# Split-precision "part" takes of rows 14 and 15: row-sum buffer narrowed, SBUF placement of `part_run` and `parts`, and the semaphore counts and waits that follow

A Trainium2 kernel in raw Bass, reviewed for correctness before it was run.

## The reference

~~~python
import numpy as np
import jax
import jax.numpy as jnp
def _softmax(x, axis=-1):
    return jax.nn.softmax(x, axis=axis)
def _gelu(x):
    return jax.nn.gelu(x, approximate=True)
def _silu(x):
    return jax.nn.silu(x)
def _sigmoid(x):
    return jax.nn.sigmoid(x)
def _layernorm(x, axis=-1, eps=1e-05):
    m = jnp.mean(x, axis=axis, keepdims=True)
    v = jnp.var(x, axis=axis, keepdims=True)
    return (x - m) / jnp.sqrt(v + eps)
def _scatter_add(tgt, idx, src, axis=0):
    return tgt.at[idx].add(src)
def _segment_sum(src, seg, n):
    return jax.ops.segment_sum(src, seg, n)
kernel_name = 'mk_adj_resnorm_d2_adj_r2_c3e8ef'
def setup_inputs(seed: int=0):
    np.random.seed(seed)
    _w = jnp.asarray
    def _rec_inputs():
        import jax
        import jax.numpy as jnp
        _gk = jax.random.key(seed)
        x = -0.000929 + 1 * jax.random.normal(jax.random.fold_in(_gk, 1), (8192, 128), jnp.float32)
        _a = jax.random.bernoulli(jax.random.fold_in(_gk, 2), 0.000244141, (8192, 8192))
        _a = jnp.logical_or(_a, jnp.swapaxes(_a, -1, -2))
        _a = jnp.logical_or(_a, jnp.eye(8192, dtype=bool))
        _af = _a.astype(jnp.float32)
        _af = _af * jax.random.uniform(jax.random.fold_in(_gk, 3), (8192, 8192), jnp.float32, 0.05, 1)
        adj = _af
        return (x, adj)
    x, adj = _rec_inputs()
    def _L0_gnn_setup():
        import jax, jax.numpy as jnp
        import numpy as np
        OVERFLOW_MARGIN = 1e-08
        N, D, OUT = (4096, 128, 128)
        key = jax.random.key(seed)
        k1, k2, k3 = jax.random.split(key, 3)
        values = jax.random.normal(k1, (N, D), dtype=jnp.float32)
        adjacency = jax.random.uniform(k2, (N, N), dtype=jnp.float32)
        W = jax.random.normal(k3, (D, OUT), dtype=jnp.float32) * 0.05
        b = jnp.zeros((OUT,), dtype=jnp.float32)
        return {'values': values, 'adjacency': adjacency, 'W': W, 'b': b}
    _L0_gnn_all = _L0_gnn_setup()
    _L0_gnn_in = {k: v for k, v in _L0_gnn_all.items() if k in ('W', 'b')}
    del _L0_gnn_all
    def _L1_gnn_setup():
        import jax, jax.numpy as jnp
        import numpy as np
        N = 8192
        C = 128
        F = 128
        key = jax.random.key(seed)
        k1, k2, k3, k4 = jax.random.split(key, 4)
        X = jax.random.normal(k1, (N, C), dtype=jnp.float32)
        adj = jax.random.uniform(k2, (N, N), dtype=jnp.float32)
        W = jax.random.normal(k3, (C, F), dtype=jnp.float32) * 0.05
        b = jax.random.normal(k4, (F,), dtype=jnp.float32) * 0.05
        return {'X': X, 'adj': adj, 'W': W, 'b': b}
    _L1_gnn_all = _L1_gnn_setup()
    _L1_gnn_in = {k: v for k, v in _L1_gnn_all.items() if k in ('W', 'b')}
    del _L1_gnn_all
    return {'x': x, 'adj': adj, 'L0_gnn_W': _L0_gnn_in['W'], 'L0_gnn_b': _L0_gnn_in['b'], 'L1_gnn_W': _L1_gnn_in['W'], 'L1_gnn_b': _L1_gnn_in['b']}
def reference(x, adj, L0_gnn_W, L0_gnn_b, L1_gnn_W, L1_gnn_b):
    import jax
    import jax.numpy as jnp
    def _L0_gnn_ref(values, adjacency, W, b):
        import jax, jax.numpy as jnp
        import numpy as np
        OVERFLOW_MARGIN = 1e-08
        N, D, OUT = (4096, 128, 128)
        fc_sc = values @ W + b
        d = jnp.sum(adjacency, axis=1)
        d_inv_sqrt = 1.0 / (jnp.sqrt(d) + OVERFLOW_MARGIN)
        laplacian = adjacency * d_inv_sqrt[:, None] * d_inv_sqrt[None, :]
        return laplacian @ fc_sc
    def _L1_gnn_ref(X, adj, W, b):
        import jax, jax.numpy as jnp
        import numpy as np
        N = 8192
        C = 128
        F = 128
        adj_hat = adj + jnp.eye(adj.shape[0], dtype=adj.dtype)
        d_inv_sqrt = 1.0 / jnp.sqrt(jnp.sum(adj_hat, axis=1))
        adj_norm = adj_hat * d_inv_sqrt[:, None] * d_inv_sqrt[None, :]
        out = adj_norm @ (X @ W) + b
        return jax.nn.relu(out)
    x = _layernorm(x + _L0_gnn_ref(x, adj, L0_gnn_W, L0_gnn_b), axis=-1)
    x = _layernorm(x + _L1_gnn_ref(x, adj, L1_gnn_W, L1_gnn_b), axis=-1)
    return x
_drawn_inputs = setup_inputs
def setup_inputs(seed=0):
    import zlib
    import numpy as np
    out = dict(_drawn_inputs(seed))
    spreads = {'L0_gnn_b': (0.0, 0.1)}
    factors = {}
    for name, (base, spread) in spreads.items():
        noise = np.random.default_rng([zlib.crc32(name.encode()), seed]).standard_normal(out[name].shape)
        drawn = base * np.exp(spread * noise) if base else spread * noise
        out[name] = jnp.asarray(drawn.astype(out[name].dtype))
    for name, factor in factors.items():
        out[name] = (out[name] * factor).astype(out[name].dtype)
    return out
~~~

## The kernel before

This version read memory that it had not written, or went out of bounds:

~~~text
RuntimeError: Attempt to read data for sbuf tensor x_t_72 (id: 29) accessed memory that's potentially conflicting with
  - part_run_92 (line 364, 
~~~

Parts that the change does not touch are left out, as marked.

~~~python
from contextlib import ExitStack
import concourse.bass as bass
from concourse import mybir
P = 128
N = 8192
T = 512
Q = T // P
NB = N // T
TILE = Q * T
HALF = TILE // 2
HQ = Q // 2
NEAR = [3, 3, 3, 3, 3, 3, 3, 2, 2, 1, 3, 3, 1, 4, 2, 6]
FAR_PARTS = 4
OWN_SLOTS = 3
H_SLOTS, LENT1_SLOTS = 4, 14
SHORT_HELD = (5, 9, 10, 11, 12, 13)
LENT3_SLOTS = 6
RING = 4
MORE = 2
AHEAD = {1: 0, 2: 1, 3: 2}
BANKS = 6
PART_ROWS = (14, 15)
PART_COLUMNS = range(6, 10)
PART_AFTER = {14: 4.0, 15: 7.0}
PART_FIRST = 0.5
PART_SPLIT, PART_CAST, PART_LOW, PART_SUM, PART_TURN = 3, 4, 2, 3, 2
W = P + 1
SPILLED, NAT_AT = 9, 7
NAT_BYTES = 16384
PANEL_TAIL = 3
FOLDED, SCALED, NEAR_EVERY, FLUSH_LAG = 2.0, 4.0, 1.2, 0.8
SPLIT_LAG = 2
SPLIT_EARLY = 2
PREPARE = 3
LASTING = 15
OWN_LATER, OWN_CORNER = 1, 2
TURN_EVERY, TURN1_LAG, FEATURES1_LAG = 2, 3, 1
ROWS3 = [r for k in range(NB // 2) for r in (NB - 1 - k, k)]
ALU = mybir.AluOpType
ACT = mybir.ActivationFunctionType
AX = mybir.AxisListType
# ... lines 42 to 78 left out
class Plan:
    def __init__(self):
# ... lines 81 to 180 left out
        for u in self.native_takes:
            banks = range(BANKS - len(PART_ROWS) if u < clear else BANKS)
            for half in range(2):
# ... lines 184 to 186 left out
                self.last_visit[b] = len(self.visit_bank) - 1
        for i in PART_ROWS:
            self.pe_before.setdefault(self.parts_of[i][-1] + PART_TURN, []).append(("turn_parts", i))
        lo_order = []
        for u, (n, i, j, layers) in enumerate(self.takes):
# ... lines 192 to 229 left out
        for u, (n, _, _, _) in enumerate(self.takes):
            sweep = self.loads[n][0]
            ring = [(0, b) for b in range(RING)] + ([(sweep, b) for b in range(MORE)] if sweep == 3 or u <= last_late0 else [])
            for half in range(2):
# ... lines 234 to 240 left out
                where[b] = 2 * u + half
        self.landings, seen = [], [0] * len(holds)
        self.summed, self.far_summed, total, far_total = [], [], 0, 0
        for n, (sweep, i, j) in enumerate(self.loads):
# ... lines 245 to 261 left out
        for u in self.native_takes:
            dve.append((lo_key(u, 0), "flush", u))
        for u in self.part_takes:
            n = self.takes[u][0]
            act.append(((max(order[u - PART_CAST], n + 0.1), 0.5, u, 0), "part_high", u))
            dve.append((max(lo_key(u - PART_SUM, 0)[:2], (n + 0.1, 0)) + (u - PART_SUM, 0.3), "part_sum", u))
            dve.append((max(lo_key(u - PART_LOW, 0)[:2], (n + 0.1, 0)) + (u - PART_LOW, 0.5), "part_low", u))
        for j in PART_COLUMNS:
            k = self.parts_in[j][0] - PART_SPLIT
            act.append(((order[k], 0.1, k, 0), "part_split_high", j))
            dve.append((lo_key(k, 0)[:2] + (k, 0.2), "part_split_low", j))
        for i in PART_ROWS:
            k = self.parts_of[i][-1]
            act.append(((order[k + 1], 0.6, 0, 0), "empty_parts", i))
            dve.append((lo_key(k + PART_TURN, 0)[:2] + (k + PART_TURN, -1), "add_parts", i))
# ... lines 277 to 354 left out
):
    plan = Plan()
    loads, takes, end = plan.loads, plan.takes, plan.end
    SLOTS = OWN_SLOTS + LENT1_SLOTS + LENT3_SLOTS
    with ExitStack() as ctx:
        def sem(name):
            return ctx.enter_context(nc.semaphore(name))
# ... lines 362 to 380 left out
        nat_last = at(feat1_at, "nat_last", [P, (NB - SPILLED) * Q, W])
        ring_at = take_bytes(2 * RING * HALF * 4)
        high_ring = {0: at(ring_at, "high0", [P, RING, HALF], F32R)}
        low_ring = {0: at(ring_at + RING * HALF * 4, "low0", [P, RING, HALF], F32R)}
        own_at = take_bytes(OWN_SLOTS * TILE * 4)
        own = at(own_at, "own", [P, OWN_SLOTS, TILE])
# ... lines 387 to 392 left out
        offset = feat0_at + LENT3_SLOTS * TILE * 4
        high_ring[2] = at(high0_at, "high2", [P, MORE, HALF], F32R)
        low_ring[2] = at(feat0_at, "low2", [P, MORE, HALF], F32R)
        high_ring[3] = at(offset, "high3", [P, MORE, HALF], F32R)
        low_ring[3] = at(offset + MORE * HALF * 4, "low3", [P, MORE, HALF], F32R)
        stage_at_byte = take_bytes(2 * T * 4)
        stage = at(stage_at_byte, "stage", [P, 2, T])
        o = at(stage_at_byte, "o", [P, 2, Q, P])
        scratch = take_bytes(8 * T * 4 + 64)
        run = at(scratch, "run", [P, TILE])
        rowsum = at(scratch + 16 * T, "rowsum", [P, T])
        x_t = at(scratch + 20 * T, "x_t", [P, 2, T])
        biased = at(scratch + 28 * T, "biased", [P, Q, P])
        x_in = at(scratch, "x_in", [P, 2, Q, P])
        nat_in = at(scratch + 8 * T, "nat_in", [P, 2, Q, W])
        sums_in = at(scratch + 8 * T, "sums_in", [P, 2, T])
        rest = scratch + 16 * T + 64
        h = at(rest, "h", [P, Q, P])
        x1 = at(rest + 4 * T, "x1", [P, Q, P])
        z = at(rest + 4 * T, "z", [P, Q, P])
        x1_t = at(rest + 8 * T, "x1_t", [P, T])
        late_t = at(rest + 12 * T, "late_t", [P, T])
        y_t = at(rest + 8 * T, "y_t", [P, 2, T])
        w_sb = put("w_sb", [P, P])
        b_sb = put("b_sb", [P, P])
        ident = put("ident", [P, P])
        own_sum_at, own_in_at = take_bytes(2 * T * 4), take_bytes(2 * T * 4)
        own_sum = at(own_sum_at, "own_sum", [P, 2, Q, P])
        own_in = at(own_in_at, "own_in", [P, 2, Q, P])
        part_f_high = at(own_sum_at, "part_f_high", [P, Q, P], F32R)
        part_f_low = at(own_sum_at + 4 * T, "part_f_low", [P, Q, P], F32R)
        part_high1_at = take_bytes(HALF * 4)
        part_high = [at(own_in_at, "part_high0", [P, HALF], F32R), at(part_high1_at, "part_high1", [P, HALF], F32R)]
        part_run = at(rest, "part_run", [P, len(PART_ROWS), HALF])
        parts = at(stage_at_byte, "parts", [P, len(PART_ROWS), T])
        ones = put("ones", [P, 1])
        scale = put("scale", [P, NB, 2, Q])
        far_parts = put("far_parts", [P, NB, Q, FAR_PARTS])
        far = put("far", [P, Q])
        deg = put("deg", [P, 2, Q])
        root = put("root", [P, 2, Q])
        half = put("half", [P, 2, Q])
        minus_half = put("minus_half", [P, Q])
        inv = put("inv", [P, 2, Q])
        margin = put("margin", [P, 2, Q])
        stats = at(part_high1_at + 0, "stats", [P, Q, 6])
        moments = at(part_high1_at + 128, "moments", [P, Q, 2])
        var = at(part_high1_at + 256, "var", [P, Q])
        rstd = at(part_high1_at + 384, "rstd", [P, Q])
        shift = at(part_high1_at + 512, "shift", [P, Q])
        def raw(n):
            s = plan.slot[n]
            if s < OWN_SLOTS:
                return own[:, s, :]
            s -= OWN_SLOTS
            if s < LENT1_SLOTS:
                return lent1_h[:, s, :] if s < H_SLOTS else lent1[:, s - H_SLOTS, :]
            return lent3[:, s - LENT1_SLOTS, :]
        def raw_low(n):
            s = plan.slot[n]
            if s < OWN_SLOTS:
                return own_r[:, s, :]
            s -= OWN_SLOTS
            return lent1_h_r[:, s, :] if s < H_SLOTS else lent1_r[:, s - H_SLOTS, :]
        def nat(i):
# ... lines 458 to 466 left out
        acc = [ctx.enter_context(nc.psum_tensor(f"acc{b}", [P, T], F32)) for b in range(BANKS)]
        turned = ctx.enter_context(nc.psum_tensor("turned", [P, T], F32))
        mixed = ctx.enter_context(nc.psum_tensor("mixed", [P, T], F32))
# ... lines 470 to 481 left out
        low_ready = sem("low_ready")
        halves_used = sem("halves_used")
        tile_summed = sem("tile_summed")
        far_summed = sem("far_summed")
# ... lines 486 to 499 left out
        part_low_ready = sem("part_low_ready")
        part_summed = sem("part_summed")
        part_f_high_ready = sem("part_f_high_ready")
        part_f_ready = sem("part_f_ready")
# ... lines 504 to 548 left out
        def _(sp):
            sp.dma_start(w_sb[:, :], w0).then_inc(const_landed, 16)
            sp.dma_start(b_sb[:, :], b0.partition_broadcast(P)).then_inc(const_landed, 16)
            for n, (sweep, i, j) in enumerate(loads):
                if n in plan.phase_start:
                    k = plan.phase_start.index(n)
                    if k >= 2:
                        sp.wait_ge(mixed0_done, k - 1)
                    sp.dma_start(x_t[:, k % 2, :], x_cols[:, k * T:(k + 1) * T]).then_inc(x_t_landed[k % 2], 16)
                m = plan.held_before[n]
                if m is not None:
                    if loads[m][0] == 0:
                        sp.wait_ge(far_summed, plan.far_summed[m])
                    elif loads[m][0] == 1:
                        if loads[m][2] >= loads[m][1]:
                            sp.wait_ge(tile_summed, plan.summed[m])
                        sp.wait_ge(halves_used, 2 * plan.take_of[m] + 2)
                    else:
                        sp.wait_ge(low_ready, 2 * (plan.take_of[m] - plan.natives) + 2)
                elif plan.slot[n] >= OWN_SLOTS + LENT1_SLOTS:
                    sp.wait_ge(halves_used, 2 * plan.lent_again + 2)
                source = adj_far[plan.far_summed[n] - 1] if sweep == 0 else adj_tiles[i, j]
                sp.dma_start(raw(n), source).then_inc(tile_landed[plan.slot[n]], 16)
        @block.gpsimd
        def _(pool):
# ... lines 574 to 629 left out
                        stored(i)
                        if m >= 2:
                            pool.wait_ge(y_t_ready, m - 1)
                        pool.dma_start(sums_in[:, r, :], sums_rows[i]).then_inc(x_landed[r], 16)
                elif kind == "store_out":
                    r = third[i] % 2
                    pool.wait_ge(out_ready, third[i] + 1)
                    pool.dma_start(out[i], o[:, r]).then_inc(out_stored[r], 16)
            for r in range(2):
                pool.wait_ge(out_stored[r], 16 * (NB // 2))
        @block.tensor
        def _(pe):
            for u in range(end + 1):
                for kind, i in plan.pe_before.get(u, []):
                    if kind == "features0":
                        if i == 0:
                            pe.wait_ge(const_landed, 32)
                        else:
                            pe.wait_ge(mixed0_used, i)
                        pe.wait_ge(x_t_landed[i % 2], 16 * (i // 2 + 1))
                        for q in range(Q):
                            mm = nc.tensor.matmul(mixed_q[:, q, :], x_t[:, i % 2, q * P:(q + 1) * P], w_sb[:, :],
                                                  start=True, stop=True)
                        mm.then_inc(mixed0_done, 1)
                    elif kind == "degree":
                        if i == 0:
                            pe.wait_ge(consts_ready, 1)
                        pe.wait_ge(row_folded, i + 1)
                        pieces = [rowsum[:, :]]
                        if i in PART_ROWS:
                            pe.wait_ge(part_summed, 2 * plan.part_at[plan.parts_of[i][-1]] + 2)
                            pieces += [part_run[:, PART_ROWS.index(i), k * T:(k + 1) * T] for k in range(2)]
                        for q in range(Q):
                            for k, piece in enumerate(pieces):
                                mm = nc.tensor.matmul(turned[:, q:q + 1], piece[:, q * P:(q + 1) * P], ones[:, :],
                                                      start=(k == 0), stop=(k == len(pieces) - 1))
                        mm.then_inc(degree_done, 1)
                    elif kind == "turn_parts":
                        m = plan.part_ended.index(i)
                        pe.wait_ge(ident_ready, 1)
                        pe.wait_ge(parts_copied, m + 1)
                        for q in range(Q):
                            mm = nc.tensor.transpose(acc[plan.part_bank[i]][:, q * P:(q + 1) * P],
                                                     parts[:, m, q * P:(q + 1) * P], ident[:, :])
                        mm.then_inc(parts_turned, 1)
                    elif kind == "turn0":
                        pe.wait_ge(x1_t_ready, up(i))
                        pe.wait_ge(sums0_ready, late[i] + 1)
                        for q in range(Q):
                            mm = nc.tensor.transpose(turned_q[:, q, :], late_t[:, q * P:(q + 1) * P], ident[:, :])
                        mm.then_inc(turn0_done, 1)
                    elif kind == "turn1":
                        if i == NB - 1:
                            pe.wait_ge(ident_ready, 1)
                            pe.wait_ge(deg_ready, NB)
                        else:
                            pe.wait_ge(x1_t_ready, up(i))
                        pe.wait_ge(x1_ready, up(i) + 1)
                        for q in range(Q):
                            mm = nc.tensor.transpose(turned_q[:, q, :], x1[:, q, :], ident[:, :])
                        mm.then_inc(turn1_done, 1)
                    elif kind == "features1":
# ... lines 692 to 714 left out
                if u < plan.natives:
                    if u in plan.part_at:
                        m = plan.part_at[u]
                        bank = acc[plan.part_bank[i]][:, :]
                        first, last = plan.parts_of[i][0], plan.parts_of[i][-1]
                        pe.wait_ge(part_f_ready, PART_COLUMNS.index(j) + 1)
                        for half in range(2):
                            a_high, a_low = part_high[half], raw_low(n)[:, half * HALF:(half + 1) * HALF]
                            pe.wait_ge(part_low_ready, 2 * m + half + 1)
                            for c in range(HQ):
                                q = half * HQ + c
                                chunk = slice(c * T, (c + 1) * T)
                                nc.tensor.matmul(bank, part_f_high[:, q, :], a_high[:, chunk], start=(u == first and q == 0),
                                                 stop=False)
                                nc.tensor.matmul(bank, part_f_high[:, q, :], a_low[:, chunk], start=False, stop=False)
                                mm = nc.tensor.matmul(bank, part_f_low[:, q, :], a_high[:, chunk], start=False,
                                                      stop=(u == last and q == Q - 1))
                            mm.then_inc(halves_used, 1)
                        continue
                    pe.wait_ge(feat0_ready, j + 1)
                    pe.wait_ge(tile_landed[plan.slot[n]], 16 * plan.landings[n])
                    for half in range(2):
# ... lines 737 to 740 left out
                        elif plan.visit_bank[v] in plan.part_bank.values():
                            pe.wait_ge(parts_added, len(PART_ROWS))
                        for c in range(HQ):
                            rows = slice((half * HQ + c) * P, (half * HQ + c + 1) * P)
                            for q in range(Q):
                                mm = nc.tensor.matmul(bank[:, c * W:(c + 1) * W], raw(n)[:, q * T:(q + 1) * T][:, rows],
                                                      feat0[:, j * Q + q, :], start=(q == 0), stop=(q == Q - 1))
                        mm.then_inc(halves_used, 1)
                    continue
                for layer in layers:
                    g = plan.group[u][layer]
                    if u == plan.first[g]:
                        if plan.bank_turn[g] > 0:
                            pe.wait_ge(bank_emptied[plan.bank[g]], plan.bank_turn[g])
                        else:
                            pe.wait_ge(parts_added, len(PART_ROWS))
                            if plan.bank[g] in plan.last_visit:
                                pe.wait_ge(visit_flushed, plan.last_visit[plan.bank[g]] + 1)
                    if layer == 0:
                        pe.wait_ge(split_ready, plan.splits.index(j) + 1)
                    else:
                        pe.wait_ge(feat1_ready, up(j) + 1)
                for half in range(2):
                    a_high, a_low = high(2 * u + half), low(2 * u + half)
                    pe.wait_ge(low_ready, 2 * (u - plan.natives) + half + 1)
                    for layer in layers:
                        g = plan.group[u][layer]
                        for c in range(HQ):
# ... lines 769 to 771 left out
                            bank = acc[plan.bank[g]][:, :]
                            nc.tensor.matmul(bank, f_high, a_high[:, chunk], start=(u == plan.first[g] and q == 0), stop=False)
                            nc.tensor.matmul(bank, f_high, a_low[:, chunk], start=False, stop=False)
                            mm = nc.tensor.matmul(bank, f_low, a_high[:, chunk], start=False,
                                                  stop=(u == plan.last[g] and q == Q - 1))
                    mm.then_inc(halves_used, 1)
        @block.scalar
        def _(act):
            for kind, i in plan.act:
                if kind == "high":
# ... lines 782 to 786 left out
                    for half in range(2):
                        m = 2 * i + half
                        act.wait_ge(halves_used, plan.half_before[m] + 1)
                        nc.scalar.copy(high(m), raw(n)[:, half * HALF:(half + 1) * HALF])\
                            .then_inc(high_ready, 1)
                elif kind == "far":
                    act.wait_ge(tile_landed[plan.slot[i]], 16 * plan.landings[i])
                    if plan.far_summed[i] == 1:
                        act.wait_ge(consts_ready, 1)
                    _, r, t = loads[i]
                    for q, k, first, past in far_pieces(r, t):
                        piece = raw(i)[:, first:past]
                        ins = nc.scalar.activation(piece, piece, ACT.Copy, accum_out=far_parts[:, r, q, k:k + 1])
                    ins.then_inc(far_summed, 1)
                elif kind == "part_high":
                    n, m = takes[i][0], plan.part_at[i]
                    act.wait_ge(tile_landed[plan.slot[n]], 16 * plan.landings[n])
                    for half in range(2):
                        if m > 0:
                            act.wait_ge(halves_used, 2 * plan.part_takes[m - 1] + half + 1)
                        nc.scalar.copy(part_high[half][:, :], raw(n)[:, half * HALF:(half + 1) * HALF])\
                            .then_inc(part_high_ready, 1)
                elif kind == "part_split_high":
                    k = PART_COLUMNS.index(i)
                    if k > 0:
                        act.wait_ge(halves_used, 2 * plan.parts_in[PART_COLUMNS[k - 1]][-1] + 2)
                    act.wait_ge(feat0_ready, i + 1)
                    nc.scalar.copy(part_f_high[:, :, :], feat0[:, i * Q:(i + 1) * Q, :P]).then_inc(part_f_high_ready, 1)
                elif kind == "empty_parts":
                    m = plan.part_ended.index(i)
                    act.wait_ge(halves_used, 2 * plan.parts_of[i][-1] + 2)
                    nc.scalar.copy(parts[:, m, :], acc[plan.part_bank[i]][:, :]).then_inc(parts_copied, 1)
                elif kind == "split_high":
                    if i == plan.splits[0]:
                        act.wait_ge(halves_used, 2 * plan.natives)
                        act.wait_ge(tile_summed, plan.summed[-1])
                        act.wait_ge(far_summed, plan.far_summed[-1])
                    nc.scalar.copy(feat_high[0][:, i * Q:(i + 1) * Q, :], feat0[:, i * Q:(i + 1) * Q, :P])\
                        .then_inc(split_high_ready, 1)
                elif kind == "empty_right1":
                    g = ("right1", i)
                    b, m = plan.bank[g], stage_at[(kind, i)]
                    act.wait_ge(halves_used, 2 * plan.last[g] + 2)
                    if m >= 2:
                        act.wait_ge(sums_stored[m % 2], 16 * (m // 2))
                    nc.scalar.copy(stage[:, m % 2, :], acc[b][:, :]).then_inc(bank_emptied[b], 1)
                    act.wait_ge(bank_emptied[b], plan.bank_turn[g] + 1)
                    act.sem_inc(staged, 1)
                elif kind == "empty_late0":
                    g = ("late0", i)
                    b = plan.bank[g]
                    act.wait_ge(halves_used, 2 * plan.last[g] + 2)
                    if late[i] == 0:
                        act.wait_ge(scale_ready, NB)
                    else:
                        act.wait_ge(turn0_done, late[i])
                    nc.scalar.copy(late_t[:, :], acc[b][:, :]).then_inc(bank_emptied[b], 1)
                    act.wait_ge(bank_emptied[b], plan.bank_turn[g] + 1)
                    act.sem_inc(sums0_ready, 1)
                elif kind == "make_out":
                    m = third[i]
# ... lines 848 to 850 left out
                    else:
                        for r in range(2):
                            act.wait_ge(sums_stored[r], 16 * len([k for k in stage_at.values() if k % 2 == r]))
                    for q in range(Q):
                        ins = nc.scalar.activation(o[:, m % 2, q, :], h[:, q, :], ACT.Identity, bias=shift[:, q:q + 1],
# ... lines 856 to 860 left out
                elif kind == "features1_high":
                    act.wait_ge(mixed1_done, up(i) + 1)
                    if plan.feature_clear[i] > 0:
                        act.wait_ge(halves_used, plan.feature_clear[i])
                    for q in range(Q):
                        ins = nc.scalar.activation(feat_high[1][:, i * Q + q, :], mixed_q[:, q, :], ACT.Copy,
# ... lines 867 to 869 left out
        def _(dve):
# ... lines 871 to 880 left out
            def moments_of_h():
# ... lines 882 to 886 left out
                then(ins)
                nc.vector.tensor_scalar(var[:, :], moments[:, :, 1], 1e-5, None, ALU.add).then_inc(var_ready, 1)
            def normalise(m, dst, done):
                dve.wait_ge(rstd_ready, m + 1)
# ... lines 891 to 895 left out
            for kind, i in plan.dve:
                if kind == "low":
                    n = takes[i][0]
                    for half in range(2):
                        m = 2 * i + half
                        dve.wait_ge(high_ready, m - 2 * plan.natives + 1)
                        nc.vector.tensor_tensor(low(m), raw(n)[:, half * HALF:(half + 1) * HALF],
                                                high(m).bitcast(F32), ALU.subtract).then_inc(low_ready, 1)
                elif kind == "sum":
                    held_back.append(i)
                    if len(held_back) == 2:
                        if loads[i][1] > 0:
                            dve.wait_ge(row_folded, loads[i][1])
                        for n in held_back:
                            dve.wait_ge(tile_landed[plan.slot[n]], 16 * plan.landings[n])
                        nc.vector.tensor_tensor(run[:, :], raw(held_back[0]), raw(i), ALU.add).then_inc(tile_summed, 1)
                    elif len(held_back) > 2:
                        dve.wait_ge(tile_landed[plan.slot[i]], 16 * plan.landings[i])
                        dve.wait_ge(tile_summed, plan.summed[i] - 1)
                        nc.vector.tensor_tensor(run[:, :], run[:, :], raw(i), ALU.add).then_inc(tile_summed, 1)
                elif kind == "fold":
                    n = held_back[-1]
                    whole = run[:, :]
                    if len(held_back) == 1:
                        dve.wait_ge(tile_landed[plan.slot[n]], 16 * plan.landings[n])
                        dve.wait_ge(row_folded, i)
                        whole = raw(n)
                    else:
                        dve.wait_ge(tile_summed, plan.summed[n])
                    then(nc.vector.tensor_tensor(run[:, :HALF], whole[:, :HALF], whole[:, HALF:], ALU.add))
                    if len(held_back) == 1:
                        dve.sem_inc(tile_summed, 1)
                    held_back.clear()
                    if i > 0:
                        dve.wait_ge(degree_done, i)
                    nc.vector.tensor_tensor(rowsum[:, :], run[:, :T], run[:, T:HALF], ALU.add).then_inc(row_folded, 1)
                elif kind == "part_sum":
                    n, m = takes[i][0], plan.part_at[i]
                    r = takes[i][1]
                    run_of = part_run[:, PART_ROWS.index(r), :]
                    dve.wait_ge(tile_landed[plan.slot[n]], 16 * plan.landings[n])
                    if i == plan.parts_of[r][0]:
                        nc.vector.tensor_tensor(run_of, raw(n)[:, :HALF], raw(n)[:, HALF:], ALU.add).then_inc(part_summed, 2)
                    else:
                        for half in range(2):
                            dve.wait_ge(part_summed, 2 * m + half)
                            nc.vector.tensor_tensor(run_of, run_of, raw(n)[:, half * HALF:(half + 1) * HALF], ALU.add)\
                                .then_inc(part_summed, 1)
                elif kind == "part_low":
                    n, m = takes[i][0], plan.part_at[i]
                    dve.wait_ge(part_summed, 2 * m + 2)
                    for half in range(2):
                        part = slice(half * HALF, (half + 1) * HALF)
                        dve.wait_ge(part_high_ready, 2 * m + half + 1)
                        nc.vector.tensor_tensor(raw_low(n)[:, part], raw(n)[:, part], part_high[half][:, :].bitcast(F32),
                                                ALU.subtract).then_inc(part_low_ready, 1)
                elif kind == "part_split_low":
                    dve.wait_ge(part_f_high_ready, PART_COLUMNS.index(i) + 1)
                    nc.vector.tensor_tensor(part_f_low[:, :, :], feat0[:, i * Q:(i + 1) * Q, :P],
                                            part_f_high[:, :, :].bitcast(F32), ALU.subtract).then_inc(part_f_ready, 1)
                elif kind == "add_parts":
                    m = plan.part_ended.index(i)
                    dve.wait_ge(parts_turned, m + 1)
                    dve.wait_ge(visit_flushed, flushed(max(u for u in plan.row_takes[i] if u < plan.parts_of[i][-1] + PART_TURN)))
                    nc.vector.tensor_tensor(nat(i)[:, :, :P], nat(i)[:, :, :P],
                                            acc[plan.part_bank[i]][:, :].rearrange("p (q f) -> p q f", q=Q), ALU.add)\
                        .then_inc(parts_added, 1)
                elif kind == "flush":
                    _, r, j, _ = takes[i]
                    before = [u for u in plan.row_takes[r] if u < i]
                    for half in range(2):
                        v = 2 * plan.native_at[i] + half
                        summed = acc[plan.visit_bank[v]][:, :HQ * W].rearrange("p (c f) -> p c f", c=HQ)
                        part = nat(r)[:, half * HQ:(half + 1) * HQ, :]
                        dve.wait_ge(halves_used, 2 * i + half + 1)
                        if r in PART_ROWS and i >= plan.parts_of[r][-1] + PART_TURN:
                            dve.wait_ge(parts_added, plan.part_ended.index(r) + 1)
                        if before:
                            dve.wait_ge(visit_flushed, 2 * plan.native_at[before[-1]] + half + 1)
                            ins = nc.vector.tensor_tensor(part, part, summed, ALU.add)
                        else:
                            ins = nc.vector.tensor_copy(part, summed)
                        ins.then_inc(visit_flushed, 1)
                elif kind == "take_degree":
# ... lines 980 to 983 left out
                    dve.wait_ge(far_summed, plan.far_summed[plan.row_end[i]])
                    then(nc.vector.tensor_reduce(far[:, :], far_parts[:, i, :, :], AX.X, ALU.add))
                    if i > 0:
                        dve.wait_ge(visit_flushed, flushed(plan.left_takes[i][-1]))
                        then(nc.vector.tensor_tensor(far[:, :], far[:, :], nat(i)[:, :, P], ALU.add))
                    nc.vector.tensor_tensor(deg[:, 0, :], turned[:, 0:Q], far[:, :], ALU.add)
                    nc.vector.scalar_tensor_tensor(out=deg[:, 1, :], in0=turned[:, 0:Q], scalar=1.0, in1=far[:, :],
                                                   op0=ALU.add, op1=ALU.add).then_inc(deg_ready, 1)
                elif kind == "make_scale":
                    dve.wait_ge(mixed0_done, i + 1)
                    if i > 0:
                        dve.wait_ge(feat0_ready, i)
                    for q in range(Q):
                        ins = nc.vector.tensor_tensor(biased[:, q, :], mixed_q[:, q, :], b_sb[:, :], ALU.add)
                    ins.then_inc(mixed0_used, 1)
                    dve.wait_ge(root_ready, i + 1)
                    then(nc.vector.tensor_tensor(inv[:, :, :], root[:, :, :], margin[:, :, :], ALU.add))
                    nc.vector.reciprocal(scale[:, i, :, :], inv[:, :, :]).then_inc(scale_ready, 1)
                elif kind == "features0":
# ... lines 1003 to 1010 left out
                elif kind == "split_low":
                    k = plan.splits.index(i)
                    dve.wait_ge(split_high_ready, k + 1)
                    rows = slice(i * Q, (i + 1) * Q)
                    nc.vector.tensor_tensor(feat_low[0][:, rows, :], feat0[:, rows, :P],
                                            feat_high[0][:, rows, :].bitcast(F32), ALU.subtract).then_inc(split_ready, 1)
                elif kind == "prepare":
# ... lines 1018 to 1022 left out
                    for q in range(Q):
                        ins = nc.vector.scalar_tensor_tensor(
                            out=x_in[:, r, q, :], in0=early_sums[:, q, :P], scalar=scale[:, i, 0, q:q + 1],
                            in1=x_in[:, r, q, :], op0=ALU.mult, op1=ALU.add)
                    ins.then_inc(prepared, 1)
                elif kind == "add_x":
# ... lines 1029 to 1037 left out
                    for q in range(Q):
                        ins = nc.vector.scalar_tensor_tensor(
                            out=h[:, q, :], in0=turned_q[:, q, :] if i in late else nat(i)[:, q, :P],
                            scalar=scale[:, i, 0, q:q + 1], in1=x_in[:, r, q, :], op0=ALU.mult, op1=ALU.add)
                    ins.then_inc(h_ready, 1)
                    dve.wait_ge(h_ready, up(i) + 1)
# ... lines 1044 to 1056 left out
                elif kind == "empty_left1":
                    g = ("left1", i)
                    b, m, (r, loaded) = plan.bank[g], third[i], ring_of_x1(i)
                    dve.wait_ge(halves_used, 2 * plan.last[g] + 2)
                    if m >= 2:
                        dve.wait_ge(turn_out_done, m - 1)
                    if i == NB - 1:
                        ins = nc.vector.tensor_copy(y_t[:, r, :], acc[b][:, :])
                    else:
                        dve.wait_ge(x_landed[r], loaded)
                        ins = nc.vector.tensor_tensor(y_t[:, r, :], acc[b][:, :], sums_in[:, r, :], ALU.add)
                    ins.then_inc(bank_emptied[b], 1)
                    dve.wait_ge(bank_emptied[b], plan.bank_turn[g] + 1)
                    dve.sem_inc(y_t_ready, 1)
                elif kind == "add_own":
# ... lines 1072 to 1077 left out
                    then(nc.vector.tensor_tensor(own_sum[:, r], feat_high[1][:, rows, :].bitcast(F32),
                                                 feat_low[1][:, rows, :].bitcast(F32), ALU.add))
                    for q in range(Q):
                        ins = nc.vector.scalar_tensor_tensor(
                            out=own_sum[:, r, q, :], in0=own_sum[:, r, q, :], scalar=scale[:, i, 1, q:q + 1],
                            in1=b_sb[:, :], op0=ALU.mult, op1=ALU.add)
                    ins.then_inc(own_added, 1)
                elif kind == "add_x1":
# ... lines 1086 to 1093 left out
                    for q in range(Q):
                        ins = nc.vector.scalar_tensor_tensor(
                            out=z[:, q, :], in0=turned_q[:, q, :], scalar=scale[:, i, 1, q:q + 1],
                            in1=own_in[:, r, q, :], op0=ALU.mult, op1=ALU.add)
                    ins.then_inc(z_ready, 1)
                    dve.wait_ge(z_ready, 2 * m + 1)
                    dve.wait_ge(x_landed[r], loaded)
                    nc.vector.scalar_tensor_tensor(out=h[:, :, :], in0=z[:, :, :], scalar=0.0,
                                                   in1=x_in[:, r], op0=ALU.max, op1=ALU.add).then_inc(z_ready, 1)
                    dve.wait_ge(z_ready, 2 * m + 2)
                    moments_of_h()
# ... lines 1105 to 1110 left out
def kernel(x, adj, L0_gnn_W, L0_gnn_b, L1_gnn_W, L1_gnn_b):
# ... lines 1112 to 1129 left out
    args = [nc.dram_tensor(name, a.shape, F32, kind="ExternalInput").ap() for name, a in arrays.items()]
    args.append(nc.dram_tensor("out_rows", (NB, P, Q, P), F32, kind="ExternalOutput").ap())
    args.append(nc.dram_tensor("x1_rows", (NB, P, Q, P), F32, kind="Internal").ap())
    args.append(nc.dram_tensor("sums_rows", (NB, P, T), F32, kind="Internal").ap())
    args.append(nc.dram_tensor("nat_rows", (SPILLED, P, Q, W), F32, kind="Internal").ap())
    args.append(nc.dram_tensor("own_rows", (NB, P, Q, P), F32, kind="Internal").ap())
# ... lines 1136 to 1140 left out
~~~

## The change

The change removes the overlap between the part rows' running sum and the live scratch buffers `rowsum`, `x_t` and `biased`. `part_run` is folded over all four chunks to T columns per row, so it fits in the `stage` bytes, which are idle until layer 1. `parts` moves to the `own_sum` bytes, on top of `part_f_high` and `part_f_low`, and its copy out of PSUM now waits until the last part take has read those operands. Each part take now counts Q on `part_summed`, and the degree matmul adds one piece instead of two.

~~~diff
--- before.py
+++ after.py
@@ -422,10 +422,10 @@
         part_f_high = at(own_sum_at, "part_f_high", [P, Q, P], F32R)
         part_f_low = at(own_sum_at + 4 * T, "part_f_low", [P, Q, P], F32R)
         part_high1_at = take_bytes(HALF * 4)
         part_high = [at(own_in_at, "part_high0", [P, HALF], F32R), at(part_high1_at, "part_high1", [P, HALF], F32R)]
-        part_run = at(rest, "part_run", [P, len(PART_ROWS), HALF])
-        parts = at(stage_at_byte, "parts", [P, len(PART_ROWS), T])
+        part_run = at(stage_at_byte, "part_run", [P, len(PART_ROWS), T])
+        parts = at(own_sum_at, "parts", [P, len(PART_ROWS), T])
         ones = put("ones", [P, 1])
         scale = put("scale", [P, NB, 2, Q])
         far_parts = put("far_parts", [P, NB, Q, FAR_PARTS])
         far = put("far", [P, Q])
@@ -656,10 +656,10 @@
                             pe.wait_ge(consts_ready, 1)
                         pe.wait_ge(row_folded, i + 1)
                         pieces = [rowsum[:, :]]
                         if i in PART_ROWS:
-                            pe.wait_ge(part_summed, 2 * plan.part_at[plan.parts_of[i][-1]] + 2)
-                            pieces += [part_run[:, PART_ROWS.index(i), k * T:(k + 1) * T] for k in range(2)]
+                            pe.wait_ge(part_summed, Q * plan.part_at[plan.parts_of[i][-1]] + Q)
+                            pieces.append(part_run[:, PART_ROWS.index(i), :])
                         for q in range(Q):
                             for k, piece in enumerate(pieces):
                                 mm = nc.tensor.matmul(turned[:, q:q + 1], piece[:, q * P:(q + 1) * P], ones[:, :],
                                                       start=(k == 0), stop=(k == len(pieces) - 1))
@@ -813,9 +813,9 @@
                     act.wait_ge(feat0_ready, i + 1)
                     nc.scalar.copy(part_f_high[:, :, :], feat0[:, i * Q:(i + 1) * Q, :P]).then_inc(part_f_high_ready, 1)
                 elif kind == "empty_parts":
                     m = plan.part_ended.index(i)
-                    act.wait_ge(halves_used, 2 * plan.parts_of[i][-1] + 2)
+                    act.wait_ge(halves_used, 2 * plan.part_takes[-1] + 2)
                     nc.scalar.copy(parts[:, m, :], acc[plan.part_bank[i]][:, :]).then_inc(parts_copied, 1)
                 elif kind == "split_high":
                     if i == plan.splits[0]:
                         act.wait_ge(halves_used, 2 * plan.natives)
@@ -933,18 +933,18 @@
                     n, m = takes[i][0], plan.part_at[i]
                     r = takes[i][1]
                     run_of = part_run[:, PART_ROWS.index(r), :]
                     dve.wait_ge(tile_landed[plan.slot[n]], 16 * plan.landings[n])
-                    if i == plan.parts_of[r][0]:
-                        nc.vector.tensor_tensor(run_of, raw(n)[:, :HALF], raw(n)[:, HALF:], ALU.add).then_inc(part_summed, 2)
-                    else:
-                        for half in range(2):
-                            dve.wait_ge(part_summed, 2 * m + half)
-                            nc.vector.tensor_tensor(run_of, run_of, raw(n)[:, half * HALF:(half + 1) * HALF], ALU.add)\
-                                .then_inc(part_summed, 1)
+                    first = i == plan.parts_of[r][0]
+                    if first:
+                        nc.vector.tensor_tensor(run_of, raw(n)[:, :T], raw(n)[:, T:2 * T], ALU.add).then_inc(part_summed, 2)
+                    for q in range(2 if first else 0, Q):
+                        dve.wait_ge(part_summed, Q * m + q)
+                        nc.vector.tensor_tensor(run_of, run_of, raw(n)[:, q * T:(q + 1) * T], ALU.add)\
+                            .then_inc(part_summed, 1)
                 elif kind == "part_low":
                     n, m = takes[i][0], plan.part_at[i]
-                    dve.wait_ge(part_summed, 2 * m + 2)
+                    dve.wait_ge(part_summed, Q * m + Q)
                     for half in range(2):
                         part = slice(half * HALF, (half + 1) * HALF)
                         dve.wait_ge(part_high_ready, 2 * m + half + 1)
                         nc.vector.tensor_tensor(raw_low(n)[:, part], raw(n)[:, part], part_high[half][:, :].bitcast(F32),
~~~

## The check

The check is the build for the chip, then a run in the instruction-level simulator with its race detector on. The run must end, and the outputs must be finite and agree with the reference within bounds. The ways it can end:

A. it passes
B. a data race: two accesses to the same memory (SBUF, PSUM or DRAM) that nothing orders, a PSUM bank conflict among them
C. a semaphore race: a wait that different increments can meet, or an increment or clear that is not ordered with a wait and can change what the wait sees
D. deadlock or hang: instructions wait on each other for ever, whether the build finds the cycle, the simulator stops, or the run times out
E. NaN or inf turns up in an output or on the way
F. wrong values: finite, but they differ from the reference by more than the check allows
G. a read of memory that was never written or still holds another tile's data, or an access out of bounds
H. the build refuses the kernel: no space, an operand or instruction that the hardware rules do not allow, or a check of the builder such as low-precision accumulation
I. the chip stops the program with an error

## The review, before the run

**Space and aliasing of `part_run`.** It is now 2·512·4 = 4096 bytes, exactly `take_bytes(2 * T * 4)`. The old placement covered scratch bytes 16T+64 to 32T+64, over `x_t` at 20T to 28T; that conflict is gone. The other tenants of these bytes are `stage` and `o`. `stage` is first written by `empty_right1`, whose takes need `feat1_ready`. That follows `turn1`, where PE does `pe.wait_ge(deg_ready, NB)`, so both part-row degree reads have finished. Safe.

**`part_summed` counts.** A first take adds 2+1+1 and any other take 1+1+1+1, so every take adds Q = 4. In-loop waits are `Q * m + q`: 4m+2 and 4m+3 for a first take, 4m to 4m+3 otherwise. Each value needs all earlier DVE increments, so no other increment can satisfy it early. `part_low` and `degree` wait for 4m+4. The in-place adds have the same-engine wait that the Trainium skill's "VectorE: DVE Perf Modes" page requires. Safe.

**Sum and degree values.** Four chunks of T are added, then contracted with `ones`; this equals the old two pieces. In `turned`, each q finishes its two matmuls before the next `start`. Clearing the bank's written bits without clearing data (the Trainium skill's "PSUM — Partial Sum Buffer" page) therefore loses nothing. Numerics are otherwise unchanged.

**`parts` over `part_f_high`/`part_f_low`.** Sizes match: 2048 + 2048 bytes. The last readers of `part_f_*` are the matmuls of the last part take. `act.wait_ge(halves_used, 2 * plan.part_takes[-1] + 2)` orders the overwrite after them, and transitively after the DVE write of `part_f_low`. `own_sum` proper is used only after layer-1 features exist. There is no race or stale read here.

**What that wait does to progress: the least trusted place.** The copy for each row used to wait for that row's own last take. It now waits for the last part take of both rows. The PE side did not move: `self.pe_before.setdefault(self.parts_of[i][-1] + PART_TURN, []).append(("turn_parts", i))`, with `PART_TURN` = 2.

Call the last takes of the earlier-ending and later-ending rows k and k'. Before take k+2, PE executes `turn_parts` and stops at `pe.wait_ge(parts_copied, m + 1)` with m = 0. `parts_copied` reaches 1 only after ACT sees `halves_used >= 2k'+2`. PE supplies that only by finishing take k'.

- If k' = k+1, take k' is already issued and the chain completes.
- If k' >= k+2, PE waits for ACT and ACT waits for a take that PE has not reached. No third engine can break this cycle.

The building of `takes` is not shown, so the spacing must be inferred. `part_split_high` waits for `parts_in[PART_COLUMNS[k - 1]][-1]`, which forces the two rows to interleave by column; the final two part takes are therefore the two rows in column 9. `PART_AFTER = {14: 4.0, 15: 7.0}` appears to set them about three positions apart, with 4.0 equal to `SCALED`.

The single pair of `part_high` buffers and the offsets `PART_CAST` 4, `PART_SUM` 3 and `PART_LOW` 2 also suit spaced part takes. Adjacent ones would stall PE on cast and subtraction. With k' = k+3, PE stops before take k+2 having supplied only 2k+4 increments, while ACT wants 2k+8. If k' lay more than five takes away, ACT's own `part_high` for k' would also sit behind the blocked copy.

**Remaining doubt.** If only loads without takes fall between the two, k' = k+1 and this passes. The rest of the part path (`add_parts`, and bank reuse after `parts_added`) may also be untested, since the previous run stopped early. Its waits read consistently.

Chances: A 0.20, B 0.05, C 0.01, D 0.61, E 0.01, F 0.04, G 0.06, H 0.02, I 0.00.

Forecast: D

## The result

The version deadlocked.

~~~text
DeadlockException: Deadlock detected!
simulate(): machine quiescent with 14 timeline(s) still parked — deadlock:
  core 0 I-10831: parked on SemWait { wait: SyncWait { sync_type: semaphore, id: 140, ant_name: Some("halves_used"), wait_mode: sem_ge_imm, wait_value: Some(278), wait_reg: None }, receive_overhead_ns: 8 }
  core 0 I-10833: parked on DeviceAcquire { device: Engine { engine: Activation, component: WAIT_STAGE }, role: OTHER, parts: DeviceParts { mask: 65535, mode: 0 } }
  core 0 I-1245: parked on SemWait { wait: SyncWait { sync_type: semaphore, id: 170, ant_name: Some("visit_flushed"), wait_mode: sem_ge_imm, wait_value: Some(264), wait_reg: None }, receive_overhead_ns: 8 }
  core 0 I-13775: parked on SemWait { wait: SyncWait { sync_type: semaphore, id: 163, ant_name: Some("parts_turned"), wait_mode: sem_ge_imm, wait_value: Some(1), wait_reg: None }, receive_overhead_ns: 11 }
  core 0 I-4369: parked on DeviceAcquire { device: Engine { engine: PE, component: WAIT_STAGE }, role: OTHER, parts: DeviceParts { mask: 65535, mode: 0 } }
  core 0 I-4369: parked on SemWait { wait: SyncWait { sync_type: semaphore, id: 162, ant_name: Some("parts_copied"), wait_mode: sem_ge_imm, wait_value: Some(1), wait_reg: None }, receive_overhead_ns: 29 }
  core 0 I-4370: parked on DeviceAcquire { device: Engine { engine: PE, component: WAIT_STAGE }, role: OTHER, parts: DeviceParts { mask: 65535, mode: 0 } }
  core 0 I-4371: parked on DeviceAcquire { device: Engine { engine: PE, component: WAIT_STAGE }, role: OTHER, parts: DeviceParts { mask: 65535, mode: 0 } }
  core 0 I-4372: parked on DeviceAcquire { device: Engine { engine: PE, component: WAIT_STAGE }, role: OTHER, parts: DeviceParts { mask: 65535, mode: 0 } }
  core 0 I-4375: parked on DeviceAcquire { device: Engine { engine: PE, component: WAIT_STAGE }, role: OTHER, parts: DeviceParts { mask: 65535, mode: 0 } }
  core 0 I-608: parked on SemWait { wait: SyncWait { sync_type: semaphore, id: 140, ant_name: Some("halves_used"), wait_mode: sem_ge_imm, wait_value: Some(266), wait_reg: None }, receive_overhead_ns: 0 }
  Core 0: PE waits for ACT, ACT waits for PE.
  Core 0: PE is stuck at I-4369 (Matmult, kernel.py:672): parts_copied (Sem162) is 0 and must be >= 1. ACT I-10831 (TensorCopy, kernel.py:818) would add 1, but ACT is stuck at it; 1 more instruction would add to it.
  Core 0: ACT is stuck at I-10831 (TensorCopy, kernel.py:818): halves_used (Sem140) is 264 and must be >= 278. PE I-4383 (Matmult, kernel.py:746) would add 1, but comes 12 instructions after I-4369, where PE is stuck; 597 more instructions would add to it.
[cut]
~~~

## The repair

A later version passed the same check. Against the failing version:

~~~diff
--- before.py
+++ after.py
@@ -180,19 +180,19 @@
         clear = self.part_takes[-1] + PART_TURN
         for u in self.native_takes:
             banks = range(BANKS - len(PART_ROWS) if u < clear else BANKS)
             for half in range(2):
                 b = min(banks, key=lambda b: self.last_visit.get(b, -1))
                 self.visit_bank.append(b)
                 self.visit_after.append(self.last_visit.get(b))
                 self.last_visit[b] = len(self.visit_bank) - 1
         for i in PART_ROWS:
-            self.pe_before.setdefault(self.parts_of[i][-1] + PART_TURN, []).append(("turn_parts", i))
+            self.pe_before.setdefault(self.part_takes[-1] + PART_TURN, []).append(("turn_parts", i))
         lo_order = []
         for u, (n, i, j, layers) in enumerate(self.takes):
             key = (order[u] + (FLUSH_LAG if u < self.natives else SPLIT_LAG), 0.3)
             lo_order.append(max(key, lo_order[-1] if lo_order else key))
         self.take_of = {n: u for u, (n, _, _, _) in enumerate(self.takes)}
         last_late0 = max(self.last[g] for g in self.last if g[0] == "late0")
         self.lent_again = last_late0
         holds = [None] * (OWN_SLOTS + LENT1_SLOTS + LENT3_SLOTS)
         self.slot, self.held_before = [], []
@@ -265,19 +265,19 @@
             n = self.takes[u][0]
             act.append(((max(order[u - PART_CAST], n + 0.1), 0.5, u, 0), "part_high", u))
             dve.append((max(lo_key(u - PART_SUM, 0)[:2], (n + 0.1, 0)) + (u - PART_SUM, 0.3), "part_sum", u))
             dve.append((max(lo_key(u - PART_LOW, 0)[:2], (n + 0.1, 0)) + (u - PART_LOW, 0.5), "part_low", u))
         for j in PART_COLUMNS:
             k = self.parts_in[j][0] - PART_SPLIT
             act.append(((order[k], 0.1, k, 0), "part_split_high", j))
             dve.append((lo_key(k, 0)[:2] + (k, 0.2), "part_split_low", j))
         for i in PART_ROWS:
-            k = self.parts_of[i][-1]
+            k = self.part_takes[-1]
             act.append(((order[k + 1], 0.6, 0, 0), "empty_parts", i))
             dve.append((lo_key(k + PART_TURN, 0)[:2] + (k + PART_TURN, -1), "add_parts", i))
         for u in range(self.natives, self.end):
             act.append((hi_key(u, 0) + (0,), "high", u))
             dve.append((lo_key(u, 0) + (0,), "low", u))
         for n in range(NB * NB):
             sweep, i, j = self.loads[n]
             if sweep == 0:
                 act.append(((n, 0, 0, 0), "far", n))
@@ -950,31 +950,31 @@
                         nc.vector.tensor_tensor(raw_low(n)[:, part], raw(n)[:, part], part_high[half][:, :].bitcast(F32),
                                                 ALU.subtract).then_inc(part_low_ready, 1)
                 elif kind == "part_split_low":
                     dve.wait_ge(part_f_high_ready, PART_COLUMNS.index(i) + 1)
                     nc.vector.tensor_tensor(part_f_low[:, :, :], feat0[:, i * Q:(i + 1) * Q, :P],
                                             part_f_high[:, :, :].bitcast(F32), ALU.subtract).then_inc(part_f_ready, 1)
                 elif kind == "add_parts":
                     m = plan.part_ended.index(i)
                     dve.wait_ge(parts_turned, m + 1)
-                    dve.wait_ge(visit_flushed, flushed(max(u for u in plan.row_takes[i] if u < plan.parts_of[i][-1] + PART_TURN)))
+                    dve.wait_ge(visit_flushed, flushed(max(u for u in plan.row_takes[i] if u < plan.part_takes[-1] + PART_TURN)))
                     nc.vector.tensor_tensor(nat(i)[:, :, :P], nat(i)[:, :, :P],
                                             acc[plan.part_bank[i]][:, :].rearrange("p (q f) -> p q f", q=Q), ALU.add)\
                         .then_inc(parts_added, 1)
                 elif kind == "flush":
                     _, r, j, _ = takes[i]
                     before = [u for u in plan.row_takes[r] if u < i]
                     for half in range(2):
                         v = 2 * plan.native_at[i] + half
                         summed = acc[plan.visit_bank[v]][:, :HQ * W].rearrange("p (c f) -> p c f", c=HQ)
                         part = nat(r)[:, half * HQ:(half + 1) * HQ, :]
                         dve.wait_ge(halves_used, 2 * i + half + 1)
-                        if r in PART_ROWS and i >= plan.parts_of[r][-1] + PART_TURN:
+                        if r in PART_ROWS and i >= plan.part_takes[-1] + PART_TURN:
                             dve.wait_ge(parts_added, plan.part_ended.index(r) + 1)
                         if before:
                             dve.wait_ge(visit_flushed, 2 * plan.native_at[before[-1]] + half + 1)
                             ins = nc.vector.tensor_tensor(part, part, summed, ALU.add)
                         else:
                             ins = nc.vector.tensor_copy(part, summed)
                         ins.then_inc(visit_flushed, 1)
                 elif kind == "take_degree":
                     dve.wait_ge(degree_done, i + 1)
~~~

## Which parts matter

Each of these was run through the same check:

- the repair without its part at lines 959 to 959 (from `dve.wait_ge(visit_flushed, flushed(max(u for u in plan.row_takes[i] if`) of the failing version: passed the check
- the repair without its part at lines 971 to 971 (from `if r in PART_ROWS and i >= plan.parts_of[r][-1] + PART_TURN:`) of the failing version: passed the check
- only the part of the repair at lines 189 to 189 (from `self.pe_before.setdefault(self.parts_of[i][-1] + PART_TURN, []).append`) of the failing version: deadlocked, as before
- only the part of the repair at lines 274 to 274 (from `k = self.parts_of[i][-1]`) of the failing version: deadlocked, as before
- only the part of the repair at lines 959 to 959 (from `dve.wait_ge(visit_flushed, flushed(max(u for u in plan.row_takes[i] if`) of the failing version: deadlocked, as before
- only the part of the repair at lines 971 to 971 (from `if r in PART_ROWS and i >= plan.parts_of[r][-1] + PART_TURN:`) of the failing version: deadlocked, as before

## Why

The change moved `parts` onto the bytes of `part_f_high` and `part_f_low`. ACT's copy in `empty_parts` therefore had to wait until the last part take of both rows had read them: `act.wait_ge(halves_used, 2 * plan.part_takes[-1] + 2)`. The places of the copy, the transpose and the add were still set by each row's own last take, through `plan.parts_of[i][-1]`.

**The numbers.**
- ACT waits for 278 = 2·138 + 2, so `part_takes[-1]` is take 138.
- `halves_used` stands at 264, so takes 0 to 131 are finished and PE is in front of take 132.
- `turn_parts` stands at the row's last take plus `PART_TURN` = 2, so the earlier-ending row's last part take is 130. The message does not say whether this is row 14 or row 15.

**Code order.** On PE, `turn_parts` with m = 0 (I-4369) stands before take 132, and take 138 comes later. On ACT, the copy for m = 0 (I-10831) has the key `order[131]`.

PE waits at `pe.wait_ge(parts_copied, m + 1)` for the increment that ACT's copy would give. ACT waits at the copy for `halves_used` 278, which PE can give only by finishing take 138. DVE is a bystander: I-13775 waits for `parts_turned` >= 1, which is the wait in `add_parts`. With the old wait ACT would have needed only 2·130 + 2 = 262, which was already reached. The engines of I-608 and I-1245 are not stated.

**The repair.** Line 189 moves both `turn_parts` to `part_takes[-1] + PART_TURN`, which is before take 140. By then PE has passed take 138. That cuts the PE side of the cycle, but this line alone still deadlocked.

Line 274 explains why, since its `k` also places `empty_parts` and `add_parts`. With the old `k` = 130 the copy is keyed at `order[131]`. `part_high` for take 138 is keyed at `order[134]` or later, so ACT would stop before making an operand that take 138 needs. On DVE, `add_parts` is keyed at take 132, ahead of `part_low` for take 138, which is keyed at take 136 or later. That is a second way to close a cycle. This reading assumes that the lists are executed in key order. No message for the partial runs is printed, so which cycle closed first is not shown. Line 274 alone leaves PE's `turn_parts` before take 132, and it also deadlocked.

So lines 189 and 274 together are, by this reading, the cure, and the runs show that neither is enough by itself. They cure the fault rather than silence the check. The wide wait stays, as the shared bytes require, and everything that depends on it now comes after take 138. No PSUM plan had to change, because `clear = self.part_takes[-1] + PART_TURN` already kept native takes off the part banks until take 140.

Lines 959 and 971 are not needed to pass, each taken singly; leaving out both together was not run. They keep the flush conditions in step with the new position. The likely reason that they made no difference is that the earlier-ending row has no native take among takes 132 to 139. Otherwise, under the old line 971, its flush on DVE would wait for a `parts_added` that comes later on DVE. This is an inference, because `row_takes` is not shown.

## On a chip

The kernel would hang on a chip too. In the code PE and ACT each wait for an increment that comes later in the other's own instruction stream, and the Trainium skill's "Debugging Trainium Hangs" page names an unsatisfiable set of semaphore waits as a cause of hangs. TensorE's reordering would not help, since the Trainium skill's "TensorE: Matmul & The Clock Gate" page says that it only pulls weight loads ahead and that matmuls stay in program order.

## The review in hindsight

The review was right. The deciding step was to notice that the ACT wait had widened to both rows while "The PE side did not move", and then to compare `turn_parts` at k+2 with the take that ACT wanted. Its formula for what PE had supplied, 2k+4, gives exactly the reported 264 for k = 130.

One number was wrong. "`PART_AFTER = {14: 4.0, 15: 7.0}` appears to set them about three positions apart, with 4.0 equal to `SCALED`" rested on constants whose use is left out. The counts in the message give a gap of eight takes, so ACT wanted 2k+18, not 2k+8. The forecast did not depend on this, since any gap of two or more closes the cycle.

The side remark that beyond five takes "ACT's own `part_high` for k' would also sit behind the blocked copy" turned out to be the branch that applied. It fits the run in which line 189 alone still deadlocked.

## What to carry to other kernels

When a buffer is moved onto bytes with other readers and a wait is widened to cover them, find every instruction that depends on the waiter and check that it stands, on its own engine, after everything that the event now waited for needs from that engine. Turn the wait value into a trip number and compare it with the trip at which the engine that supplies it first blocks. Then look at the waiter's own queue and at its dependents' queues: here moving only the PE transpose, or only the ACT and DVE entries, still deadlocked.
